# A change to a kernel

A Trainium2 kernel in raw Bass. Each change is traced through the code before it is run; then its result is given, and at the end why.

## The inputs

From the reference program:

~~~python
kernel_name = 'mk_lm_tower_d2_tok_ids512_r4_74ded7'
~~~

The reference program's inputs, by name, type and shape:

~~~text
x: int32 [32, 512]
L0_tok_W: float32 [128, 50257]
L0_tok_b: float32 [128]
L0_attn_ln1_g: float32 [128]
L0_attn_ln1_b: float32 [128]
L0_attn_Wq: float32 [128, 128]
L0_attn_bq: float32 [128]
L0_attn_Wk: float32 [128, 128]
L0_attn_bk: float32 [128]
L0_attn_Wv: float32 [128, 128]
L0_attn_bv: float32 [128]
L0_attn_Wo: float32 [128, 128]
L0_attn_bo: float32 [128]
L0_attn_ln2_g: float32 [128]
L0_attn_ln2_b: float32 [128]
L0_attn_W1: float32 [128, 512]
L0_attn_b1: float32 [512]
L0_attn_W2: float32 [512, 128]
L0_attn_b2: float32 [128]
L0_ffn_gate_w: float32 [16, 128]
L0_ffn_expert_bias: float32 [16]
L0_ffn_shared_gate_up: float32 [256, 128]
L0_ffn_shared_down: float32 [128, 128]
L0_ffn_expert_gate_up: float32 [16, 256, 128]
L0_ffn_expert_down: float32 [16, 128, 128]
L1_attn_q_w: float32 [128, 128]
L1_attn_kv_w: float32 [256, 128]
L1_ffn_gfc1_w: float32 [128, 128]
L1_ffn_gfc1_b: float32 [128]
L1_ffn_gfc2_w: float32 [8, 128]
L1_ffn_gfc2_b: float32 [8]
L1_ffn_W1: float32 [512, 128]
L1_ffn_b1: float32 [512]
L1_ffn_W2: float32 [128, 512]
L1_ffn_b2: float32 [128]
L1_ffn_ln_g: float32 [128]
L1_ffn_ln_b: float32 [128]
L1_ffn_tv_W1: float32 [8, 512, 128]
L1_ffn_tv_b1: float32 [8, 512]
L1_ffn_tv_W2: float32 [8, 128, 512]
L1_ffn_tv_b2: float32 [8, 128]
L1_ffn_tv_ln_g: float32 [8, 128]
L1_ffn_tv_ln_b: float32 [8, 128]
~~~

## The kernel

This version passes the check below. Parts that the changes do not touch are left out, as marked.

~~~python
from contextlib import ExitStack
import numpy as np
import concourse.bass as bass
from concourse import mybir
F32 = mybir.dt.float32
I32 = mybir.dt.int32
U32 = mybir.dt.uint32
ALU = mybir.AluOpType
ACT = mybir.ActivationFunctionType
AX_X = mybir.AxisListType.X
P = 128
SEQS, SEQ = 32, 512
CH = SEQ // P
HEADS, DH = 8, 16
STRIPS = 4
GROUPS = HEADS // STRIPS
VW = DH + 1
FF = 512
FB = FF // P
EXPERTS, TOP_K = 16, 3
TASKS = 8
EPS = 1e-5
DEN_MIN = 1e-6
GATE_EPS = 1e-9
MERGE = 0.03
def makers(nc, ctx):
    def sb(name, shape, dt=F32):
        return ctx.enter_context(nc.sbuf_tensor(name, shape, dt))
    def ps(name, shape):
        return ctx.enter_context(nc.psum_tensor(name, shape, F32))
    def sem(name):
        return ctx.enter_context(nc.semaphore(name))
    return sb, ps, sem
def wait_apart(engine, sem, value, passed):
    engine.wait_ge(sem, value)
    engine.sem_inc(passed, 1)
def chunk(c):
    return slice(c * P, (c + 1) * P)
def layer_norm(sb, sem, name, passed):
    return {
        "stats": [sb(f"{name}_stats{p}", [P, CH, 6]) for p in range(2)],
        "mv": [sb(f"{name}_mv{p}", [P, CH, 2]) for p in range(2)],
        "ve": [sb(f"{name}_ve{p}", [P, CH]) for p in range(2)],
        "rstd": [sb(f"{name}_rstd{p}", [P, CH]) for p in range(2)],
        "stats_done": sem(f"{name}_stats_done"),
        "mv_done": sem(f"{name}_mv_done"),
        "ve_done": sem(f"{name}_ve_done"),
        "rstd_done": sem(f"{name}_rstd_done"),
        "passed": passed,
    }
def ln_measure(dve, ln, x, n, p):
    for c in range(CH):
        last = dve.bn_stats(ln["stats"][p][:, c, :], x[:, c, :])
    last.then_inc(ln["stats_done"], 1)
    wait_apart(dve, ln["stats_done"], n + 1, ln["passed"])
    for c in range(CH):
        last = dve.bn_aggr(ln["mv"][p][:, c, :], ln["stats"][p][:, c, :])
    last.then_inc(ln["mv_done"], 1)
def ln_power(pool, ln, minus_half, n, p):
    wait_apart(pool, ln["mv_done"], n + 1, ln["passed"])
    pool.tensor_scalar(ln["ve"][p][:, :], ln["mv"][p][:, :, 1], EPS, None, ALU.add).then_inc(ln["ve_done"], 1)
    pool.wait_ge(ln["ve_done"], n + 1)
    pool.tensor_tensor(ln["rstd"][p][:, :], ln["ve"][p][:, :], minus_half, ALU.pow).then_inc(ln["rstd_done"], 1)
def ln_normalise(dve, ln, out, x, n, p):
    dve.wait_ge(ln["rstd_done"], n + 1)
    for c in range(CH):
        last = dve.tensor_scalar(out[:, c, :], x[:, c, :], ln["mv"][p][:, c, 0:1], ln["rstd"][p][:, c:c + 1],
                                 ALU.subtract, ALU.mult)
    return last
def pairs(engine):
    with engine.Fori(0, SEQS // 2) as i:
        yield [2 * i, 2 * i + 1]
def linear_attention_phase(nc, a, H, consts):
    ident, minus_half, ones_row = consts["ident"], consts["minus_half"], consts["ones_row"]
    with ExitStack() as ctx:
        sb, ps, sem = makers(nc, ctx)
        passed = consts["passed"]
        two = lambda name, shape: [sb(f"a_{name}_{p}", shape) for p in range(2)]
# ... lines 79 to 92 left out
        E = two("emb", [P, CH, P])
        X0 = two("x0", [P, CH, P])
        X1 = two("x1", [P, CH, P])
        XN = two("xn", [P, CH, P])
        HT = two("ht", [P, SEQ])
        TE = two("te", [P, SEQ])
        TK = two("tk", [P, SEQ])
        QT = two("qt", [P, SEQ])
        KT = two("kt", [P, SEQ])
        Q2 = two("q2", [P, 2, SEQ])
        KK = two("kk", [P, CH, P])
        V = two("v", [P, CH, HEADS, VW])
        S = two("s", [P, CH - 1, HEADS * VW])
        AT = two("at", [P, STRIPS, 4 * P])
        DN = two("dn", [P, 2, HEADS])
        RD = two("rd", [P, 2, HEADS])
        AN = two("an", [P, CH, P])
        ANT = two("ant", [P, SEQ])
        r1 = two("r1", [P, CH])
        t1 = two("t1", [P, CH])
        B = [ps(f"a_ps{p}", [P, 4, 512]) for p in range(2)]
        ln1, ln2 = layer_norm(sb, sem, "a_ln1", passed), layer_norm(sb, sem, "a_ln2", passed)
        loaded = sem("a_loaded")
# ... lines 116 to 132 left out
        v_ready = sem("a_v_ready")
# ... lines 134 to 140 left out
        dn_ready = [sem(f"a_dn_ready{half}") for half in range(2)]
# ... lines 142 to 157 left out
        def _(sp):
            sp.dma_start(tok_ids[:, :], a["ids"]).then_inc(loaded, 16)
            sp.dma_start(tokb[:, :], a["L0_tok_b"].rearrange("(o d) -> o d", o=1).broadcast_to([P, P]))\
              .then_inc(loaded, 16)
            sp.dma_start(posb[:, :, :], a["pos"].rearrange("(c p) d -> p c d", p=P)).then_inc(loaded, 16)
            for j, name in enumerate(("L0_attn_bq", "L0_attn_bk", "L0_attn_ln1_g", "L0_attn_ln1_b",
                                      "L0_attn_ln2_g", "L0_attn_ln2_b")):
                sp.dma_start(cols[:, j:j + 1], a[name].rearrange("(d o) -> d o", o=1)).then_inc(loaded, 16)
            for j, name in enumerate(("L0_attn_Wq", "L0_attn_Wk", "L0_attn_Wv", "L0_attn_Wo")):
                sp.dma_start(w4[:, j, :], a[name]).then_inc(loaded, 16)
            sp.dma_start(w1[:, :], a["L0_attn_W1"]).then_inc(loaded, 16)
            sp.dma_start(w2[:, :, :], a["L0_attn_W2"].rearrange("(b p) d -> p b d", p=P)).then_inc(loaded, 16)
            sp.wait_ge(loaded, 16 * 19)
# ... lines 171 to 447 left out
def expert_phase(nc, a, H, consts):
    ident, minus_half = consts["ident"], consts["minus_half"]
    LAST = EXPERTS
    UNITS = EXPERTS + 1
    with ExitStack() as ctx:
        sb, ps, sem = makers(nc, ctx)
        passed = consts["passed"]
        two = lambda name, shape, dt=F32: [sb(f"e_{name}_{p}", shape, dt) for p in range(2)]
        wgu = sb("e_wgu", [P, UNITS, 2 * P])
        wdn = sb("e_wdn", [P, UNITS, P])
# ... lines 458 to 460 left out
        XN = two("xn", [P, CH, P])
        XT = two("xt", [P, SEQ])
        EX = two("ex", [P, CH, EXPERTS])
        AF = two("af", [P, CH, EXPERTS])
        SC = two("sc", [P, CH, EXPERTS])
        T8 = two("t8", [P, CH, 8])
        I8 = two("i8", [P, CH, 8], U32)
        IF = two("if", [P, CH, 8])
        OH = two("oh", [P, CH, EXPERTS, TOP_K])
        GS = two("gs", [P, CH])
        GATE = two("gate", [P, CH, EXPERTS])
        ACC = two("acc", [P, CH, P])
        SIL = two("sil", [P, SEQ])
        HID = two("hid", [P, SEQ])
        GP = [ps(f"e_gp{p}", [P, 512]) for p in range(2)]
        UP = [ps(f"e_up{p}", [P, 512]) for p in range(2)]
        DP = [ps(f"e_dp{p}", [P, 512]) for p in range(2)]
        TP = [ps(f"e_tp{p}", [P, 512]) for p in range(2)]
        ln = layer_norm(sb, sem, "e_ln", passed)
        loaded = sem("e_loaded")
# ... lines 481 to 491 left out
        dn_ready = sem("e_dn_ready")
        acc_ready = sem("e_acc_ready")
        h_ready = sem("e_h_ready")
        LOADS = 16 * 6
        block = ctx.enter_context(nc.Block())
        @block.sync
        def _(sp):
            sp.dma_start(wr[:, :], a["L0_ffn_gate_w"]).then_inc(loaded, 16)
            sp.dma_start(ebias[:, :], a["L0_ffn_expert_bias"].rearrange("(o d) -> o d", o=1)
                         .broadcast_to([P, EXPERTS])).then_inc(loaded, 16)
            sp.dma_start(wgu[:, 0, :], a["L0_ffn_shared_gate_up"]).then_inc(loaded, 16)
            sp.dma_start(wdn[:, 0, :], a["L0_ffn_shared_down"]).then_inc(loaded, 16)
            sp.dma_start(wgu[:, 1:UNITS, :], a["L0_ffn_expert_gate_up"].rearrange("e d f -> d e f"))\
              .then_inc(loaded, 16)
            sp.dma_start(wdn[:, 1:UNITS, :], a["L0_ffn_expert_down"].rearrange("e f d -> f e d"))\
              .then_inc(loaded, 16)
            sp.wait_ge(loaded, LOADS)
        @block.gpsimd
        def _(pool):
            pool.sem_inc(h_ready, 1)
            pool.iota(iota[:, :], pattern=[[1, EXPERTS]], base=0, channel_multiplier=0,
                      allow_small_or_imprecise_dtypes=True).then_inc(iota_done, 1)
            for ns in pairs(pool):
                for p, n in enumerate(ns):
                    ln_power(pool, ln, minus_half, n, p)
                for p, n in enumerate(ns):
                    pool.wait_ge(acc_ready, n * UNITS + UNITS + 1)
                    pool.tensor_copy(H[:, bass.ds(n, 1), :],
                                     ACC[p][:, :, :].rearrange("p c d -> p (c d)").unsqueeze(1)).then_inc(h_ready, 1)
        @block.scalar
        def _(act):
            for ns in pairs(act):
                for p, n in enumerate(ns):
                    act.wait_ge(xnT_ready, n + 1)
                    act.activation(XT[p][:, :], TP[p][:, :], ACT.Copy).then_inc(xt_ready, 1)
                for p, n in enumerate(ns):
                    act.wait_ge(logit_ready, n + 1)
                    act.activation(EX[p][:, :, :], TP[p][:, 0:CH * EXPERTS].rearrange("p (c e) -> p c e", c=CH),
                                   ACT.Exp, scale=-1.0).then_inc(ex_ready, 1)
                for p, n in enumerate(ns):
                    for e in range(UNITS):
                        act.wait_ge(gu_ready, n * UNITS + e + 1)
                        act.wait_ge(hid_ready, n * UNITS + max(e - 1, 0) + 1)
                        act.activation(SIL[e % 2][:, :], GP[e % 2][:, :], ACT.Silu).then_inc(sil_ready, 1)
        @block.vector
        def _(dve):
# ... lines 538 to 541 left out
            for ns in pairs(dve):
# ... lines 543 to 550 left out
                for p, n in enumerate(ns):
                    done = [2 + 9 * p]
                    def step(ins):
                        ins.then_inc(steps, 1)
                        done[0] += 1
                        wait_apart(dve, steps, ns[0] * 10 + done[0], passed)
                    dve.wait_ge(ex_ready, n + 1)
                    step(dve.tensor_scalar(EX[p][:, :, :], EX[p][:, :, :], 1.0, None, ALU.add))
# ... lines 559 to 564 left out
                    done[0] += 1
                    wait_apart(dve, steps, ns[0] * 10 + done[0], passed)
                    for c in range(CH):
                        last = dve.max_index(I8[p][:, c, :], T8[p][:, c, :], SC[p][:, c, :])
# ... lines 569 to 575 left out
                for p, n in enumerate(ns):
                    dve.tensor_reduce(GS[p][:, :], AF[p][:, :, :], AX_X, ALU.add).then_inc(gate_steps, 1)
                    dve.wait_ge(gate_steps, n * 4 + 1)
                    dve.tensor_scalar(GS[p][:, :], GS[p][:, :], GATE_EPS, None, ALU.add).then_inc(gate_steps, 1)
                    dve.wait_ge(gate_steps, n * 4 + 2)
                    dve.reciprocal(GS[p][:, :], GS[p][:, :]).then_inc(gate_steps, 1)
# ... lines 582 to 585 left out
                for p, n in enumerate(ns):
                    def add(e):
                        dve.wait_ge(dn_ready, n * UNITS + e + 1 + 1)
                        if e == 0:
                            dve.tensor_tensor(ACC[p][:, :, :], ACC[p][:, :, :],
                                              DP[0][:, :].rearrange("p (c d) -> p c d", c=CH), ALU.add)\
                               .then_inc(acc_ready, 1)
                            return
                        dve.wait_ge(acc_ready, n * UNITS + e + 1)
                        if e == 1:
                            dve.wait_ge(gate_steps, n * 4 + 4)
                        for c in range(CH):
                            last = dve.scalar_tensor_tensor(
                                out=ACC[p][:, c, :], in0=DP[e % 2][:, chunk(c)], scalar=GATE[p][:, c, e - 1:e],
                                in1=ACC[p][:, c, :], op0=ALU.mult, op1=ALU.add)
                        last.then_inc(acc_ready, 1)
                    for e in range(UNITS):
                        dve.wait_ge(sil_ready, n * UNITS + e + 1)
                        dve.wait_ge(dn_ready, n * UNITS + max(e - 1, 0) + 1)
                        dve.tensor_tensor(HID[e % 2][:, :], SIL[e % 2][:, :], UP[e % 2][:, :], ALU.mult)\
                           .then_inc(hid_ready, 1)
                        if e:
                            add(e - 1)
                    add(LAST)
        @block.tensor
        def _(pe):
            pe.sem_inc(dn_ready, 1)
            pe.wait_ge(loaded, LOADS)
            for ns in pairs(pe):
                for p, n in enumerate(ns):
                    pe.wait_ge(xn_ready, n + 1)
                    for c in range(CH):
                        last = pe.transpose(TP[p][:, chunk(c)], XN[p][:, c, :], ident)
                    last.then_inc(xnT_ready, 1)
                for p, n in enumerate(ns):
                    pe.wait_ge(xt_ready, n + 1)
                    for c in range(CH):
                        last = pe.matmul(TP[p][:, c * EXPERTS:(c + 1) * EXPERTS], XT[p][:, chunk(c)], wr[:, :],
                                         start=(c == 0), stop=(c == CH - 1), skip_group_check=True)
                    last.then_inc(logit_ready, 1)
                for p, n in enumerate(ns):
                    def down(e):
                        pe.wait_ge(hid_ready, n * UNITS + e + 1 + 1)
                        pe.wait_ge(acc_ready, n * UNITS + max(e - 1, 0) + 1)
                        for c in range(CH):
                            last = pe.matmul(DP[e % 2][:, chunk(c)], HID[e % 2][:, chunk(c)], wdn[:, e, :],
                                             start=(c == 0), stop=(c == CH - 1), skip_group_check=True)
                        last.then_inc(dn_ready, 1)
                    for e in range(UNITS):
                        pe.wait_ge(hid_ready, n * UNITS + max(e - 1, 0) + 1)
                        pe.matmul(GP[e % 2][:, :], wgu[:, e, 0:P], XT[p][:, :], start=True, stop=True)
                        pe.matmul(UP[e % 2][:, :], wgu[:, e, P:2 * P], XT[p][:, :], start=True, stop=True)\
                          .then_inc(gu_ready, 1)
                        if e:
                            down(e - 1)
                    down(LAST)
def cross_attention_phase(nc, a, H, consts):
    ident, minus_half = consts["ident"], consts["minus_half"]
    SCALE = float(P) ** -0.5
    TILES = CH * GROUPS * STRIPS
    ROUNDS = TILES // 2
    tiles = [(c, g, i) for c in range(CH) for g in range(GROUPS) for i in range(STRIPS)]
    with ExitStack() as ctx:
        sb, ps, sem = makers(nc, ctx)
        passed = consts["passed"]
        two = lambda name, shape, dt=F32: [sb(f"c_{name}_{p}", shape, dt) for p in range(2)]
        wq = sb("c_wq", [P, HEADS, 32])
        wk = sb("c_wk", [P, HEADS, 32])
        wv = sb("c_wv", [P, P])
        one_row = sb("c_one_row", [P, 1])
        X = two("x", [P, CH, P])
        XN = two("xn", [P, CH, P])
        XT = two("xt", [P, SEQ])
        QT = two("qt", [P, GROUPS, SEQ])
        KT = two("kt", [P, GROUPS, SEQ])
        V = two("v", [P, CH, HEADS, 32])
        NM = two("nm", [P, CH, GROUPS, STRIPS, 32])
        PT = two("pt", [P, 2, SEQ])
        OS = sb("c_os", [P, GROUPS, SEQ])
        RD = sb("c_rd", [P, GROUPS, CH, STRIPS])
        AO = two("ao", [P, CH, P])
        S1 = [ps(f"c_s1_{p}", [P, 512]) for p in range(2)]
        S2 = [ps(f"c_s2_{p}", [P, 2, 512]) for p in range(2)]
        O = ps("c_o", [P, GROUPS, 512])
        ln = layer_norm(sb, sem, "c_ln", passed)
        zeroed = sem("c_zeroed")
        loaded = sem("c_loaded")
        onerow_done = sem("c_onerow_done")
        x_ready = sem("c_x_ready")
        xn_ready = sem("c_xn_ready")
        xnT_ready = sem("c_xnT_ready")
        xt_ready = sem("c_xt_ready")
        q_ps = sem("c_q_ps")
        k_ps = sem("c_k_ps")
        v_ps = sem("c_v_ps")
        q_ready = sem("c_q_ready")
        k_ready = sem("c_k_ready")
        v_ready = sem("c_v_ready")
        s1_ready = sem("c_s1_ready")
        s1_read = sem("c_s1_read")
        nmT_ready = sem("c_nmT_ready")
        qmax_ready = sem("c_qmax_ready")
        s2_ready = sem("c_s2_ready")
        pt_ready = sem("c_pt_ready")
        pv_done = sem("c_pv_done")
# ... lines 691 to 694 left out
        LOADS = 16 * 3
        def twins(engine):
            with engine.Fori(0, SEQS // 2) as i:
                yield [(2 * i, i), (2 * i + 1, i + SEQS // 2)]
        block = ctx.enter_context(nc.Block())
        @block.sync
        def _(sp):
            sp.wait_ge(zeroed, 7)
            sp.dma_start(wq[:, :, 0:DH], a["L1_attn_q_w"].rearrange("c (h d) -> c h d", h=HEADS))\
              .then_inc(loaded, 16)
            sp.dma_start(wk[:, :, 0:DH], a["L1_attn_kv_w"][:, 0:P].rearrange("c (h d) -> c h d", h=HEADS))\
              .then_inc(loaded, 16)
            sp.dma_start(wv[:, :], a["L1_attn_kv_w"][:, P:2 * P]).then_inc(loaded, 16)
            sp.wait_ge(loaded, LOADS)
        @block.gpsimd
        def _(pool):
            for t in (wq, wk, V[0], V[1]):
                pool.memset(t[:, :, :] if t in (wq, wk) else t[:, :, :, :], 0.0).then_inc(zeroed, 1)
            for t in NM:
                pool.memset(t[:, :, :, :, :], 0.0).then_inc(zeroed, 1)
            pool.memset(one_row[:, :], 0.0).then_inc(zeroed, 1)
            pool.wait_ge(zeroed, 7)
            for p in range(2):
                pool.memset(V[p][:, :, :, DH:VW], 1.0).then_inc(onerow_done, 1)
            for i in range(STRIPS):
                pool.wait_ge(onerow_done, 2 + i)
                pool.affine_select(out=one_row[:, :], in_=one_row[:, :], compare_op=ALU.not_equal, fill=1.0,
                                   base=-(32 * i + DH), pattern=[[0, 1]], channel_multiplier=1)\
                    .then_inc(onerow_done, 1)
            for ns in twins(pool):
                for p, (n, place) in enumerate(ns):
                    ln_power(pool, ln, minus_half, n, p)
        @block.scalar
        def _(act):
            act.wait_ge(onerow_done, 2 + STRIPS)
            act.activation(RD[:, 0, 0, 0:1], one_row[:, :], ACT.Exp)
            def softmax(p, n):
                for r in range(ROUNDS):
                    act.wait_ge(s2_ready, n * ROUNDS + r + 1)
                    if r >= 2:
                        act.wait_ge(pv_done, n * ROUNDS + r - 1)
                    act.activation(PT[r % 2][:, :, :], S2[r % 2][:, :, :], ACT.Exp, scale=SCALE)\
                        .then_inc(pt_ready, 1)
                act.wait_ge(pv_done, n * ROUNDS + ROUNDS)
                act.activation(OS[:, :, :], O[:, :, :], ACT.Copy).then_inc(os_ready, 1)
            for ns in twins(act):
                for p, (n, place) in enumerate(ns):
                    act.wait_ge(xnT_ready, n + 1)
                    act.activation(XT[p][:, :], S1[p][:, :], ACT.Copy).then_inc(xt_ready, 1)
                for p, (n, place) in enumerate(ns):
                    act.wait_ge(q_ps, n + 1)
                    act.activation(QT[p][:, :, :], S2[0][:, :, :], ACT.Copy).then_inc(q_ready, 1)
                    act.wait_ge(v_ps, n + 1)
                    act.activation(V[p][:, :, :, 0:DH], S1[p][:, :].rearrange("p (c h d) -> p c h d", c=CH, h=HEADS),
                                   ACT.Copy).then_inc(v_ready, 1)
                for p, (n, place) in enumerate(ns):
                    softmax(p, n)
        @block.vector
        def _(dve):
            dve.wait_ge(onerow_done, 2 + STRIPS)
            def maxima(p, n):
                for r, (c, g, i) in enumerate(tiles):
                    dve.wait_ge(s1_ready, n * TILES + r + 1)
                    dve.tensor_reduce(NM[p][:, c, g, i, DH:VW], S1[r % 2][:, :], AX_X, ALU.max, negate=True)\
                       .then_inc(s1_read, 1)
            def add_maxima(p, n):
                dve.wait_ge(nmT_ready, n + 1)
                for g in range(GROUPS):
                    last = dve.tensor_tensor(QT[p][:, g, :], QT[p][:, g, :], S1[g][:, :], ALU.add)
                last.then_inc(qmax_ready, 1)
            def finish(p, n, place):
                dve.wait_ge(oT_ready, n + 1)
                for g in range(GROUPS):
                    sums = S1[g][:, :].rearrange("p (c i v) -> p c i v", c=CH, i=STRIPS)
                    last = dve.reciprocal(RD[:, g, :, :], sums[:, :, :, DH])
                last.then_inc(rd_ready, 1)
                dve.wait_ge(rd_ready, n + 1)
                for g in range(GROUPS):
                    o = S1[g][:, :].rearrange("p (c i v) -> p c i v", c=CH, i=STRIPS)
                    out = AO[p][:, :, :].rearrange("p c (d h) -> p c h d", h=HEADS)[:, :, g * STRIPS:(g + 1) * STRIPS, :]
                    last = dve.tensor_tensor(out, o[:, :, :, 0:DH],
                                             RD[:, g, :, :].unsqueeze(3).broadcast_to([P, CH, STRIPS, DH]), ALU.mult)
                last.then_inc(ao_ready, 1)
                dve.wait_ge(ao_ready, n + 1)
                dve.tensor_tensor(H[:, bass.ds(place, 1), :], X[p][:, :, :].rearrange("p c d -> p (c d)").unsqueeze(1),
                                  AO[p][:, :, :].rearrange("p c d -> p (c d)").unsqueeze(1), ALU.add)
            for ns in twins(dve):
                for p, (n, place) in enumerate(ns):
                    x = H[:, bass.ds(place, 1), :].rearrange("p o (c d) -> p (o c) d", c=CH)
                    dve.tensor_copy(X[p][:, :, :], x).then_inc(x_ready, 1)
                    dve.wait_ge(x_ready, n + 1)
                    ln_measure(dve, ln, X[p], n, p)
                for p, (n, place) in enumerate(ns):
                    ln_normalise(dve, ln, XN[p], X[p], n, p).then_inc(xn_ready, 1)
                for p, (n, place) in enumerate(ns):
                    dve.wait_ge(k_ps, n + 1)
                    dve.tensor_scalar(KT[p][:, :, :], S2[1][:, :, :], one_row[:, :], None, ALU.add)\
                       .then_inc(k_ready, 1)
                (n0, place0), (n1, place1) = ns
                maxima(0, n0)
                add_maxima(0, n0)
                maxima(1, n1)
                add_maxima(1, n1)
                finish(0, n0, place0)
                finish(1, n1, place1)
        @block.tensor
        def _(pe):
            pe.wait_ge(loaded, LOADS)
            def score_for_max(p, n, r):
                c, g, i = tiles[r]
                strip = slice(32 * i, 32 * i + 32)
                if r >= 2:
                    pe.wait_ge(s1_read, n * TILES + r - 1)
                pe.matmul(S1[r % 2][:, :], QT[p][strip, g, chunk(c)], KT[1 - p][strip, g, :], start=True, stop=True)\
                  .then_inc(s1_ready, 1)
            def turn_maxima(p, n):
                pe.wait_ge(s1_read, n * TILES + TILES)
                for g in range(GROUPS):
                    for c in range(CH):
                        last = pe.transpose(S1[g][:, chunk(c)], NM[p][:, c, g, :, :].rearrange("p i v -> p (i v)"), ident)
                last.then_inc(nmT_ready, 1)
                pe.wait_ge(qmax_ready, n + 1)
            def scores(p, n, r):
                for j in range(2):
                    c, g, i = tiles[2 * r + j]
                    strip = slice(32 * i, 32 * i + 32)
                    last = pe.matmul(S2[r % 2][:, j, :], KT[1 - p][strip, g, chunk(c)], QT[p][strip, g, :],
                                     start=True, stop=True)
                last.then_inc(s2_ready, 1)
            def values(p, n, r):
                pe.wait_ge(pt_ready, n * ROUNDS + r + 1)
                for j in range(2):
                    c, g, i = tiles[2 * r + j]
                    strip = slice(32 * i, 32 * i + 32)
                    last = pe.matmul(O[strip, g, :], V[1 - p][:, c, g * STRIPS + i, :], PT[r % 2][:, j, :],
                                     start=(c == 0), stop=(c == CH - 1), skip_group_check=True)
                last.then_inc(pv_done, 1)
            def turn_output(p, n):
                pe.wait_ge(os_ready, n + 1)
                for g in range(GROUPS):
                    for c in range(CH):
                        last = pe.transpose(S1[g][:, chunk(c)], OS[:, g, chunk(c)], ident)
                last.then_inc(oT_ready, 1)
            for ns in twins(pe):
# ... lines 839 to 842 left out
                    last.then_inc(xnT_ready, 1)
                for p, (n, place) in enumerate(ns):
                    pe.wait_ge(xt_ready, n + 1)
                    if p:
                        pe.wait_ge(q_ready, ns[0][0] + 1)
                        pe.wait_ge(k_ready, ns[0][0] + 1)
                    for w, out, done in ((wq, S2[0], q_ps), (wk, S2[1], k_ps)):
                        for g in range(GROUPS):
                            last = pe.matmul(out[:, g, :],
                                             w[:, g * STRIPS:(g + 1) * STRIPS, :].rearrange("p i v -> p (i v)"),
                                             XT[p][:, :], start=True, stop=True)
                        last.then_inc(done, 1)
                    for c in range(CH):
                        last = pe.matmul(S1[p][:, chunk(c)], XT[p][:, chunk(c)], wv[:, :], start=(c == 0),
                                         stop=(c == CH - 1), skip_group_check=True)
                    last.then_inc(v_ps, 1)
                (n0, _), (n1, _) = ns
                for done in (q_ready, k_ready, v_ready):
                    pe.wait_ge(done, n1 + 1)
                for r in range(TILES):
                    score_for_max(0, n0, r)
                turn_maxima(0, n0)
                for r in range(ROUNDS):
                    scores(0, n0, r)
                    score_for_max(1, n1, 2 * r)
                    score_for_max(1, n1, 2 * r + 1)
                    if r:
                        values(0, n0, r - 1)
                values(0, n0, ROUNDS - 1)
                turn_maxima(1, n1)
                scores(1, n1, 0)
                turn_output(0, n0)
                for r in range(1, ROUNDS):
                    scores(1, n1, r)
                    values(1, n1, r - 1)
                values(1, n1, ROUNDS - 1)
                pe.wait_ge(ao_ready, n0 + 1)
                turn_output(1, n1)
def merged_ffn_phase(nc, a, H, out, consts):
    ident, minus_half, ones_row = consts["ident"], consts["minus_half"], consts["ones_row"]
    with ExitStack() as ctx:
        sb, ps, sem = makers(nc, ctx)
        passed = consts["passed"]
        two = lambda name, shape, dt=F32: [sb(f"f_{name}_{p}", shape, dt) for p in range(2)]
# ... lines 887 to 903 left out
        X = two("x", [P, CH, P])
        XN = two("xn", [P, CH, P])
        XT = two("xt", [P, SEQ])
        GH = two("gh", [P, SEQ])
        GS = two("gs", [P, 1])
        GM = two("gm", [P, 1])
        GR = two("gr", [P, P])
        GB = two("gb", [P, TASKS])
        GC = two("gc", [TASKS, P])
        DG = two("dg", [P, TASKS, P])
        WM1 = two("wm1", [P, FF])
        WM2 = two("wm2", [P, FB * P])
        BT = two("bt", [P, FB, TASKS])
        BS = two("bs", [P, FB])
        B1 = two("b1m", [P, FB])
        F = two("hid", [P, FB, SEQ])
        B = [ps(f"f_ps{p}", [P, 4, 512]) for p in range(2)]
        ln, ln_out = layer_norm(sb, sem, "f_ln", passed), layer_norm(sb, sem, "f_lno", passed)
        loaded = sem("f_loaded")
# ... lines 923 to 952 left out
        LOADS = 16 * 16
        block = ctx.enter_context(nc.Block())
        @block.sync
        def _(sp):
            row = lambda name: a[name].rearrange("(o d) -> o d", o=1)
            for tile, src in (
                (wg1[:, :], a["L1_ffn_gfc1_w"]),
                (wg2[:, :], a["L1_ffn_gfc2_w"]),
                (gb1[:, :], a["L1_ffn_gfc1_b"].rearrange("(d o) -> d o", o=1)),
                (gb2[:, :], row("L1_ffn_gfc2_b")),
                (tln[:, 0, :], a["L1_ffn_tv_ln_g"]),
                (tln[:, 1, :], a["L1_ffn_tv_ln_b"]),
                (ln8[:, 0, :], row("L1_ffn_ln_g").broadcast_to([TASKS, P])),
                (ln8[:, 1, :], row("L1_ffn_ln_b").broadcast_to([TASKS, P])),
                (lnp[:, 0, :], row("L1_ffn_ln_g").broadcast_to([P, P])),
                (lnp[:, 1, :], row("L1_ffn_ln_b").broadcast_to([P, P])),
                (tw1[:, :, :], a["L1_ffn_tv_W1"].rearrange("e d f -> d e f")),
                (w1[:, :], a["L1_ffn_W1"]),
                (b1[:, :], a["L1_ffn_b1"]),
                (tb1[:, :, :], a["L1_ffn_tv_b1"]),
                (b2[:, :, :], a["L1_ffn_b2"].rearrange("(o c d) -> o c d", o=1, c=1).broadcast_to([1, CH, P])),
                (tb2[:, :, :], a["L1_ffn_tv_b2"].unsqueeze(1).broadcast_to([TASKS, CH, P])),
            ):
                sp.dma_start(tile, src).then_inc(loaded, 16)
            for ns in pairs(sp):
                for p, n in enumerate(ns):
                    sp.wait_ge(out_ready, n + 1)
                    sp.dma_start(out[bass.ds(n, 1), :, :].rearrange("o (c p) d -> p (o c) d", p=P), XN[p][:, :, :])\
                      .then_inc(stored[p], 16)
            for p in range(2):
                sp.wait_ge(stored[p], SEQS * 8 + 16)
        @block.gpsimd
        def _(pool):
            pool.memset(ones[:, :], 1.0).then_inc(set_, 1)
            pool.memset(merge[:, :], MERGE).then_inc(set_, 1)
            pool.wait_ge(lnp_ready, 1)
            for ns in pairs(pool):
                for p, n in enumerate(ns):
                    ln_power(pool, ln, minus_half, n, p)
                for p, n in enumerate(ns):
                    pool.wait_ge(xn_ready, n + 1)
                    pool.tensor_tensor(X[p][:, :, :], X[p][:, :, :],
                                       lnp[:, 1, :].unsqueeze(1).broadcast_to([P, CH, P]), ALU.add)\
                        .then_inc(xb_ready, 1)
                for p, n in enumerate(ns):
                    ln_power(pool, ln_out, minus_half, n, p)
        @block.scalar
        def _(act):
            act.dma_start(tw2[:, :, :, :], a["L1_ffn_tv_W2"].rearrange("e (b p) d -> p e b d", p=P))\
               .then_inc(loaded, 16)
            act.dma_start(w2[:, :].rearrange("p (b d) -> p b d", b=FB), a["L1_ffn_W2"].rearrange("(b p) d -> p b d", p=P))\
               .then_inc(loaded, 16)
            act.wait_ge(loaded, LOADS + 32)
            for ns in pairs(act):
                for p, n in enumerate(ns):
                    act.wait_ge(xnT_ready, n + 1)
                    act.activation(XT[p][:, :], B[p][:, 0, :], ACT.Copy).then_inc(xt_ready, 1)
                for p, n in enumerate(ns):
                    act.wait_ge(gh_ps, n + 1)
                    act.activation(GH[p][:, :], B[p][:, 1, :], ACT.Relu, bias=gb1[:, :], accum_out=GS[p][:, :])\
                       .then_inc(gs_ready, 1)
                for p, n in enumerate(ns):
                    act.wait_ge(g_ps, n + 1)
                    act.activation(GB[p][:, :], B[p][:, 1, 0:TASKS], ACT.Copy).then_inc(gb_ready, 1)
                    act.activation(GC[p][:, :], B[p][0:TASKS, 1, P:2 * P], ACT.Copy).then_inc(gc_ready, 1)
                for p, n in enumerate(ns):
                    act.wait_ge(gb_ready, n + 1)
                    for e in range(TASKS):
                        last = act.activation(DG[p][:, e, :], ident, ACT.Copy, scale=GB[p][:, e:e + 1])
                    last.then_inc(dg_ready, 1)
                for p, n in enumerate(ns):
                    act.wait_ge(b1_steps, n * 3 + 3)
                    for fb in range(0, FB, 2):
                        act.wait_ge(hid_ready, n * FB + fb + 1)
                        act.activation(F[p][:, fb, :], B[p][:, fb, :], ACT.Relu, bias=B1[p][:, fb:fb + 1])\
                           .then_inc(relu_act, 1)
# ... lines 1029 to 1143 left out
TRANSPOSED = ("L0_ffn_gate_w", "L0_ffn_shared_gate_up", "L0_ffn_shared_down", "L0_ffn_expert_gate_up",
              "L0_ffn_expert_down", "L1_attn_q_w", "L1_attn_kv_w", "L1_ffn_gfc1_w", "L1_ffn_gfc2_w",
              "L1_ffn_W1", "L1_ffn_W2", "L1_ffn_tv_W1", "L1_ffn_tv_W2")
IN_COLUMNS = ("L0_attn_b1", "L1_ffn_b1")
def build(nc, a, out):
    with ExitStack() as ctx:
        sb, ps, sem = makers(nc, ctx)
        passed = sem("waits_passed")
        H = sb("H", [P, SEQS, SEQ])
        ident = sb("ident", [P, P])
# ... lines 1154 to 1159 left out
            def _(pool):
                pool.memset(ident[:, :], 0.0).then_inc(set_, 1)
                pool.memset(half[:, :], -0.5).then_inc(set_, 1)
                pool.memset(ones[:, :], 1.0).then_inc(set_, 1)
                pool.wait_ge(set_, 3)
                pool.affine_select(out=ident[:, :], in_=ident[:, :], compare_op=ALU.not_equal, fill=1.0, base=0,
                                   pattern=[[-1, P]], channel_multiplier=1).then_inc(ident_done, 1)
                pool.wait_ge(ident_done, 1)
# ... lines 1168 to 1173 left out
def positions():
    pos = np.arange(1, SEQ + 1, dtype=np.float32)[:, None]
    i = np.arange(P)
    exponent = np.where(i % 2 == 0, i, i + 1).astype(np.float32) / np.float32(P)
    angle = pos / np.power(np.float32(10000.0), exponent)
    return np.where(i % 2 == 0, np.cos(angle), np.sin(angle)).astype(np.float32)
def kernel(**inputs):
# ... lines 1181 to 1194 left out
    a = {k[3:]: nc.dram_tensor(k, v.shape, mybir.dt.from_np(v.dtype), kind="ExternalInput").ap()
         for k, v in arrays.items()}
    out = nc.dram_tensor("out_0", (SEQS, SEQ, P), F32, kind="ExternalOutput").ap()
# ... lines 1198 to 1201 left out
~~~

## The check

Each version is built for the chip and then run in the instruction-level simulator with its race detector on. The run must end, and the outputs must be finite and agree with the reference within bounds. A version can fail by a data race, a semaphore race, a deadlock, NaN or inf, wrong values, a read of memory that it has not written, or a refusal by the build. The simulator fills memory that was never written with NaN and refuses most reads of bytes that still belong to an earlier tile. The race detector takes semaphore waits and drains, with what follows from them, as order. Queue order serves between TensorE's matmuls and transposes, except in the row-tile case below; on another engine it does not order a compute instruction's write after an earlier compute instruction's read, whatever the distance. It also counts as data races, when nothing orders them, two engines on one PSUM bank and 32-partition quadrant, reads included; two matmuls from different row tiles of one tiling mode into one bank and quadrant; and two Pool instructions in which different Q7 cores both read or both write the same 16 partitions, the cores being counted from each operand's start partition. A wait on an engine's compute instruction covers its earlier compute instructions. Most reads of SBUF or PSUM bytes last written under another tensor's name are refused, padding included.

## Change 1, to the kernel above

~~~diff
--- before.py
+++ after.py
@@ -4,6 +4,7 @@
 from concourse import mybir
 F32 = mybir.dt.float32
 I32 = mybir.dt.int32
+BF16 = mybir.dt.bfloat16
 U32 = mybir.dt.uint32
 ALU = mybir.AluOpType
 ACT = mybir.ActivationFunctionType
@@ -471,7 +472,7 @@
         GATE = two("gate", [P, CH, EXPERTS])
         ACC = two("acc", [P, CH, P])
         SIL = two("sil", [P, SEQ])
-        HID = two("hid", [P, SEQ])
+        HID = [sb(f"e_hid_{j}", [P, SEQ]) for j in range(3)]
         GP = [ps(f"e_gp{p}", [P, 512]) for p in range(2)]
         UP = [ps(f"e_up{p}", [P, 512]) for p in range(2)]
         DP = [ps(f"e_dp{p}", [P, 512]) for p in range(2)]
@@ -601,11 +602,12 @@
                         last.then_inc(acc_ready, 1)
                     for e in range(UNITS):
                         dve.wait_ge(sil_ready, n * UNITS + e + 1)
-                        dve.wait_ge(dn_ready, n * UNITS + max(e - 1, 0) + 1)
-                        dve.tensor_tensor(HID[e % 2][:, :], SIL[e % 2][:, :], UP[e % 2][:, :], ALU.mult)\
+                        dve.wait_ge(dn_ready, n * UNITS + max(e - 2, 0) + 1)
+                        dve.tensor_tensor(HID[e % 3][:, :], SIL[e % 2][:, :], UP[e % 2][:, :], ALU.mult)\
                            .then_inc(hid_ready, 1)
-                        if e:
-                            add(e - 1)
+                        if e >= 2:
+                            add(e - 2)
+                    add(LAST - 1)
                     add(LAST)
         @block.tensor
         def _(pe):
@@ -628,7 +630,7 @@
                         pe.wait_ge(hid_ready, n * UNITS + e + 1 + 1)
                         pe.wait_ge(acc_ready, n * UNITS + max(e - 1, 0) + 1)
                         for c in range(CH):
-                            last = pe.matmul(DP[e % 2][:, chunk(c)], HID[e % 2][:, chunk(c)], wdn[:, e, :],
+                            last = pe.matmul(DP[e % 2][:, chunk(c)], HID[e % 3][:, chunk(c)], wdn[:, e, :],
                                              start=(c == 0), stop=(c == CH - 1), skip_group_check=True)
                         last.then_inc(dn_ready, 1)
                     for e in range(UNITS):
@@ -636,30 +638,39 @@
                         pe.matmul(GP[e % 2][:, :], wgu[:, e, 0:P], XT[p][:, :], start=True, stop=True)
                         pe.matmul(UP[e % 2][:, :], wgu[:, e, P:2 * P], XT[p][:, :], start=True, stop=True)\
                           .then_inc(gu_ready, 1)
-                        if e:
-                            down(e - 1)
+                        if e >= 2:
+                            down(e - 2)
+                    down(LAST - 1)
                     down(LAST)
 def cross_attention_phase(nc, a, H, consts):
     ident, minus_half = consts["ident"], consts["minus_half"]
     SCALE = float(P) ** -0.5
     TILES = CH * GROUPS * STRIPS
     ROUNDS = TILES // 2
+    PARTS = 3
+    Q_PARTS, K_PARTS = (0, 0, 1, 0, 2, 1), (0, 1, 0, 2, 0, 1)
+    ROWS = DH * len(Q_PARTS)
+    LEAD = 8
     tiles = [(c, g, i) for c in range(CH) for g in range(GROUPS) for i in range(STRIPS)]
     with ExitStack() as ctx:
         sb, ps, sem = makers(nc, ctx)
         passed = consts["passed"]
         two = lambda name, shape, dt=F32: [sb(f"c_{name}_{p}", shape, dt) for p in range(2)]
-        wq = sb("c_wq", [P, HEADS, 32])
-        wk = sb("c_wk", [P, HEADS, 32])
+        wq = sb("c_wq", [P, P])
+        wk = sb("c_wk", [P, P])
         wv = sb("c_wv", [P, P])
-        one_row = sb("c_one_row", [P, 1])
         X = two("x", [P, CH, P])
         XN = two("xn", [P, CH, P])
         XT = two("xt", [P, SEQ])
-        QT = two("qt", [P, GROUPS, SEQ])
-        KT = two("kt", [P, GROUPS, SEQ])
+        SPLIT = two("split", [P, 2, PARTS, SEQ], BF16)
+        R1 = two("r1", [P, 2, SEQ])
+        QS = two("qs", [P, HEADS, SEQ], BF16)
+        KS = two("ks", [P, HEADS, SEQ], BF16)
+        MF = two("mf", [HEADS, SEQ])
+        MR = two("mr", [HEADS, SEQ])
+        MS = two("ms", [HEADS, PARTS, SEQ], BF16)
         V = two("v", [P, CH, HEADS, 32])
-        NM = two("nm", [P, CH, GROUPS, STRIPS, 32])
+        NM = two("nm", [P, CH, HEADS])
         PT = two("pt", [P, 2, SEQ])
         OS = sb("c_os", [P, GROUPS, SEQ])
         RD = sb("c_rd", [P, GROUPS, CH, STRIPS])
@@ -668,23 +679,31 @@
         S2 = [ps(f"c_s2_{p}", [P, 2, 512]) for p in range(2)]
         O = ps("c_o", [P, GROUPS, 512])
         ln = layer_norm(sb, sem, "c_ln", passed)
+        split_dram = [nc.dram_tensor(f"c_split_dram{p}", (P, 2, PARTS, SEQ), BF16).ap() for p in range(2)]
+        max_dram = [nc.dram_tensor(f"c_max_dram{p}", (HEADS, PARTS, SEQ), BF16).ap() for p in range(2)]
         zeroed = sem("c_zeroed")
         loaded = sem("c_loaded")
-        onerow_done = sem("c_onerow_done")
+        ones_set = sem("c_ones_set")
         x_ready = sem("c_x_ready")
         xn_ready = sem("c_xn_ready")
         xnT_ready = sem("c_xnT_ready")
         xt_ready = sem("c_xt_ready")
-        q_ps = sem("c_q_ps")
-        k_ps = sem("c_k_ps")
+        qk_ps = sem("c_qk_ps")
         v_ps = sem("c_v_ps")
-        q_ready = sem("c_q_ready")
-        k_ready = sem("c_k_ready")
+        part1_ready = sem("c_part1_ready")
+        rest_ready = sem("c_rest_ready")
+        part2_ready = sem("c_part2_ready")
+        part3_ready = sem("c_part3_ready")
         v_ready = sem("c_v_ready")
+        to_dram = [sem(f"c_to_dram{p}") for p in range(2)]
+        from_dram = [sem(f"c_from_dram{p}") for p in range(2)]
+        STACKED = 16 * 2 * len(Q_PARTS)
+        BACK = STACKED + 16
+        mf_ready = sem("c_mf_ready")
+        m_steps = sem("c_m_steps")
         s1_ready = sem("c_s1_ready")
         s1_read = sem("c_s1_read")
         nmT_ready = sem("c_nmT_ready")
-        qmax_ready = sem("c_qmax_ready")
         s2_ready = sem("c_s2_ready")
         pt_ready = sem("c_pt_ready")
         pv_done = sem("c_pv_done")
@@ -699,35 +718,52 @@
         block = ctx.enter_context(nc.Block())
         @block.sync
         def _(sp):
-            sp.wait_ge(zeroed, 7)
-            sp.dma_start(wq[:, :, 0:DH], a["L1_attn_q_w"].rearrange("c (h d) -> c h d", h=HEADS))\
-              .then_inc(loaded, 16)
-            sp.dma_start(wk[:, :, 0:DH], a["L1_attn_kv_w"][:, 0:P].rearrange("c (h d) -> c h d", h=HEADS))\
-              .then_inc(loaded, 16)
+            sp.dma_start(wq[:, :], a["L1_attn_q_w"]).then_inc(loaded, 16)
+            sp.dma_start(wk[:, :], a["L1_attn_kv_w"][:, 0:P]).then_inc(loaded, 16)
             sp.dma_start(wv[:, :], a["L1_attn_kv_w"][:, P:2 * P]).then_inc(loaded, 16)
             sp.wait_ge(loaded, LOADS)
+            for ns in twins(sp):
+                for p, (n, place) in enumerate(ns):
+                    sp.wait_ge(part3_ready, n + 1)
+                    sp.dma_start(split_dram[p], SPLIT[p][:, :, :, :]).then_inc(to_dram[p], 16)
+                for p, (n, place) in enumerate(ns):
+                    sp.wait_ge(to_dram[p], 16 * ns[0][0] + 16)
+                    for stack, qk, parts in ((QS, 0, Q_PARTS), (KS, 1, K_PARTS)):
+                        for b, part in enumerate(parts):
+                            sp.dma_start(stack[p][DH * b:DH * (b + 1), :, :],
+                                         split_dram[p][:, qk, part, :].rearrange("(h d) n -> d h n", h=HEADS))\
+                              .then_inc(from_dram[p], 16)
+                for p, (n, place) in enumerate(ns):
+                    sp.wait_ge(m_steps, n * 4 + 4)
+                    sp.dma_start(max_dram[p], MS[p][:, :, :]).then_inc(to_dram[p], 16)
+                    sp.wait_ge(to_dram[p], 16 * ns[0][0] + 32)
+                    sp.dma_start(QS[p][ROWS:ROWS + PARTS, :, :], max_dram[p].rearrange("h j n -> j h n"))\
+                      .then_inc(from_dram[p], 16)
         @block.gpsimd
         def _(pool):
-            for t in (wq, wk, V[0], V[1]):
-                pool.memset(t[:, :, :] if t in (wq, wk) else t[:, :, :, :], 0.0).then_inc(zeroed, 1)
-            for t in NM:
-                pool.memset(t[:, :, :, :, :], 0.0).then_inc(zeroed, 1)
-            pool.memset(one_row[:, :], 0.0).then_inc(zeroed, 1)
-            pool.wait_ge(zeroed, 7)
             for p in range(2):
-                pool.memset(V[p][:, :, :, DH:VW], 1.0).then_inc(onerow_done, 1)
-            for i in range(STRIPS):
-                pool.wait_ge(onerow_done, 2 + i)
-                pool.affine_select(out=one_row[:, :], in_=one_row[:, :], compare_op=ALU.not_equal, fill=1.0,
-                                   base=-(32 * i + DH), pattern=[[0, 1]], channel_multiplier=1)\
-                    .then_inc(onerow_done, 1)
+                pool.memset(V[p][:, :, :, :], 0.0).then_inc(zeroed, 1)
+            for p in range(2):
+                pool.wait_ge(zeroed, 1 + p)
+                pool.memset(V[p][:, :, :, DH:VW], 1.0).then_inc(ones_set, 1)
             for ns in twins(pool):
                 for p, (n, place) in enumerate(ns):
                     ln_power(pool, ln, minus_half, n, p)
+                for p, (n, place) in enumerate(ns):
+                    pool.wait_ge(part2_ready, n + 1)
+                    pool.tensor_tensor(SPLIT[p][:, :, 2, :], R1[p][:, :, :], SPLIT[p][:, :, 1, :], ALU.subtract)\
+                        .then_inc(part3_ready, 1)
         @block.scalar
         def _(act):
-            act.wait_ge(onerow_done, 2 + STRIPS)
-            act.activation(RD[:, 0, 0, 0:1], one_row[:, :], ACT.Exp)
+            act.wait_ge(ones_set, 4)
+            act.activation(RD[:, 0, 0, 0:1], ident[:, 0:1], ACT.Exp)
+            def split_maxima(p, n):
+                act.wait_ge(nmT_ready, n + 1)
+                act.activation(MF[p][:, :], S1[0][0:HEADS, :], ACT.Copy).then_inc(mf_ready, 1)
+                act.wait_ge(mf_ready, n + 1)
+                act.activation(MS[p][:, 0, :], MF[p][:, :], ACT.Copy).then_inc(m_steps, 1)
+                act.wait_ge(m_steps, n * 4 + 2)
+                act.activation(MS[p][:, 1, :], MR[p][:, :], ACT.Copy).then_inc(m_steps, 1)
             def softmax(p, n):
                 for r in range(ROUNDS):
                     act.wait_ge(s2_ready, n * ROUNDS + r + 1)
@@ -742,26 +778,33 @@
                     act.wait_ge(xnT_ready, n + 1)
                     act.activation(XT[p][:, :], S1[p][:, :], ACT.Copy).then_inc(xt_ready, 1)
                 for p, (n, place) in enumerate(ns):
-                    act.wait_ge(q_ps, n + 1)
-                    act.activation(QT[p][:, :, :], S2[0][:, :, :], ACT.Copy).then_inc(q_ready, 1)
+                    act.wait_ge(qk_ps, n + 1)
+                    act.activation(SPLIT[p][:, :, 0, :], S2[p][:, :, :], ACT.Copy).then_inc(part1_ready, 1)
+                    act.wait_ge(rest_ready, n + 1)
+                    act.activation(SPLIT[p][:, :, 1, :], R1[p][:, :, :], ACT.Copy).then_inc(part2_ready, 1)
+                for p, (n, place) in enumerate(ns):
                     act.wait_ge(v_ps, n + 1)
                     act.activation(V[p][:, :, :, 0:DH], S1[p][:, :].rearrange("p (c h d) -> p c h d", c=CH, h=HEADS),
                                    ACT.Copy).then_inc(v_ready, 1)
-                for p, (n, place) in enumerate(ns):
-                    softmax(p, n)
+                (n0, _), (n1, _) = ns
+                split_maxima(0, n0)
+                softmax(0, n0)
+                split_maxima(1, n1)
+                softmax(1, n1)
         @block.vector
         def _(dve):
-            dve.wait_ge(onerow_done, 2 + STRIPS)
+            for p in range(2):
+                dve.memset(KS[p][ROWS:ROWS + PARTS, :, :], 1.0).then_inc(ones_set, 1)
             def maxima(p, n):
                 for r, (c, g, i) in enumerate(tiles):
                     dve.wait_ge(s1_ready, n * TILES + r + 1)
-                    dve.tensor_reduce(NM[p][:, c, g, i, DH:VW], S1[r % 2][:, :], AX_X, ALU.max, negate=True)\
+                    dve.tensor_reduce(NM[p][:, c, g * STRIPS + i:g * STRIPS + i + 1], S1[r % 2][:, :], AX_X, ALU.max, negate=True)\
                        .then_inc(s1_read, 1)
-            def add_maxima(p, n):
-                dve.wait_ge(nmT_ready, n + 1)
-                for g in range(GROUPS):
-                    last = dve.tensor_tensor(QT[p][:, g, :], QT[p][:, g, :], S1[g][:, :], ALU.add)
-                last.then_inc(qmax_ready, 1)
+            def split_maxima(p, n):
+                dve.wait_ge(m_steps, n * 4 + 1)
+                dve.tensor_tensor(MR[p][:, :], MF[p][:, :], MS[p][:, 0, :], ALU.subtract).then_inc(m_steps, 1)
+                dve.wait_ge(m_steps, n * 4 + 3)
+                dve.tensor_tensor(MS[p][:, 2, :], MR[p][:, :], MS[p][:, 1, :], ALU.subtract).then_inc(m_steps, 1)
             def finish(p, n, place):
                 dve.wait_ge(oT_ready, n + 1)
                 for g in range(GROUPS):
@@ -787,14 +830,14 @@
                 for p, (n, place) in enumerate(ns):
                     ln_normalise(dve, ln, XN[p], X[p], n, p).then_inc(xn_ready, 1)
                 for p, (n, place) in enumerate(ns):
-                    dve.wait_ge(k_ps, n + 1)
-                    dve.tensor_scalar(KT[p][:, :, :], S2[1][:, :, :], one_row[:, :], None, ALU.add)\
-                       .then_inc(k_ready, 1)
+                    dve.wait_ge(part1_ready, n + 1)
+                    dve.tensor_tensor(R1[p][:, :, :], S2[p][:, :, :], SPLIT[p][:, :, 0, :], ALU.subtract)\
+                       .then_inc(rest_ready, 1)
                 (n0, place0), (n1, place1) = ns
                 maxima(0, n0)
-                add_maxima(0, n0)
+                split_maxima(0, n0)
                 maxima(1, n1)
-                add_maxima(1, n1)
+                split_maxima(1, n1)
                 finish(0, n0, place0)
                 finish(1, n1, place1)
         @block.tensor
@@ -802,23 +845,22 @@
             pe.wait_ge(loaded, LOADS)
             def score_for_max(p, n, r):
                 c, g, i = tiles[r]
-                strip = slice(32 * i, 32 * i + 32)
+                h = g * STRIPS + i
                 if r >= 2:
                     pe.wait_ge(s1_read, n * TILES + r - 1)
-                pe.matmul(S1[r % 2][:, :], QT[p][strip, g, chunk(c)], KT[1 - p][strip, g, :], start=True, stop=True)\
+                pe.matmul(S1[r % 2][:, :], QS[p][0:ROWS, h, chunk(c)], KS[1 - p][0:ROWS, h, :], start=True, stop=True)\
                   .then_inc(s1_ready, 1)
             def turn_maxima(p, n):
-                pe.wait_ge(s1_read, n * TILES + TILES)
-                for g in range(GROUPS):
-                    for c in range(CH):
-                        last = pe.transpose(S1[g][:, chunk(c)], NM[p][:, c, g, :, :].rearrange("p i v -> p (i v)"), ident)
+                pe.wait_ge(s1_read, (n + 1) * TILES)
+                for c in range(CH):
+                    last = pe.transpose(S1[0][0:HEADS, chunk(c)], NM[p][:, c, :], ident)
                 last.then_inc(nmT_ready, 1)
-                pe.wait_ge(qmax_ready, n + 1)
+                pe.wait_ge(mf_ready, n + 1)
             def scores(p, n, r):
                 for j in range(2):
                     c, g, i = tiles[2 * r + j]
-                    strip = slice(32 * i, 32 * i + 32)
-                    last = pe.matmul(S2[r % 2][:, j, :], KT[1 - p][strip, g, chunk(c)], QT[p][strip, g, :],
+                    h = g * STRIPS + i
+                    last = pe.matmul(S2[r % 2][:, j, :], KS[1 - p][0:ROWS + PARTS, h, chunk(c)], QS[p][0:ROWS + PARTS, h, :],
                                      start=True, stop=True)
                 last.then_inc(s2_ready, 1)
             def values(p, n, r):
@@ -843,38 +885,37 @@
                     last.then_inc(xnT_ready, 1)
                 for p, (n, place) in enumerate(ns):
                     pe.wait_ge(xt_ready, n + 1)
-                    if p:
-                        pe.wait_ge(q_ready, ns[0][0] + 1)
-                        pe.wait_ge(k_ready, ns[0][0] + 1)
-                    for w, out, done in ((wq, S2[0], q_ps), (wk, S2[1], k_ps)):
-                        for g in range(GROUPS):
-                            last = pe.matmul(out[:, g, :],
-                                             w[:, g * STRIPS:(g + 1) * STRIPS, :].rearrange("p i v -> p (i v)"),
-                                             XT[p][:, :], start=True, stop=True)
-                        last.then_inc(done, 1)
+                    pe.matmul(S2[p][:, 0, :], wq[:, :], XT[p][:, :], start=True, stop=True)
+                    pe.matmul(S2[p][:, 1, :], wk[:, :], XT[p][:, :], start=True, stop=True).then_inc(qk_ps, 1)
                     for c in range(CH):
                         last = pe.matmul(S1[p][:, chunk(c)], XT[p][:, chunk(c)], wv[:, :], start=(c == 0),
                                          stop=(c == CH - 1), skip_group_check=True)
                     last.then_inc(v_ps, 1)
                 (n0, _), (n1, _) = ns
-                for done in (q_ready, k_ready, v_ready):
-                    pe.wait_ge(done, n1 + 1)
+                pe.wait_ge(v_ready, n1 + 1)
+                pe.wait_ge(rest_ready, n1 + 1)
+                for p in range(2):
+                    pe.wait_ge(from_dram[p], n0 * (BACK // 2) + STACKED)
                 for r in range(TILES):
                     score_for_max(0, n0, r)
                 turn_maxima(0, n0)
+                for r in range(LEAD):
+                    score_for_max(1, n1, r)
+                pe.wait_ge(from_dram[0], n0 * (BACK // 2) + BACK)
                 for r in range(ROUNDS):
                     scores(0, n0, r)
-                    score_for_max(1, n1, 2 * r)
-                    score_for_max(1, n1, 2 * r + 1)
+                    for t in range(LEAD + 2 * r, min(LEAD + 2 * r + 2, TILES)):
+                        score_for_max(1, n1, t)
                     if r:
                         values(0, n0, r - 1)
                 values(0, n0, ROUNDS - 1)
                 turn_maxima(1, n1)
-                scores(1, n1, 0)
                 turn_output(0, n0)
-                for r in range(1, ROUNDS):
+                pe.wait_ge(from_dram[1], n0 * (BACK // 2) + BACK)
+                for r in range(ROUNDS):
                     scores(1, n1, r)
-                    values(1, n1, r - 1)
+                    if r:
+                        values(1, n1, r - 1)
                 values(1, n1, ROUNDS - 1)
                 pe.wait_ge(ao_ready, n0 + 1)
                 turn_output(1, n1)
~~~

### Trace

1. Hunks in order.
- `BF16` is added.
- Expert phase: `HID` becomes three [P, 512] buffers. The vector wait on `dn_ready` moves from e-1 to e-2. `add` and `down` lag by two, with `LAST - 1` and `LAST` as tail.
- Cross phase tiles: `wq`/`wk` are [P, P]. New are `SPLIT`, `R1`, `QS`, `KS`, `MF`, `MR`, `MS`. `NM` shrinks. `one_row`, `QT`, `KT` go.
- New DRAM `split_dram`, `max_dram`, and semaphores `ones_set`, `qk_ps`, `part1_ready`, `rest_ready`, `part2_ready`, `part3_ready`, `to_dram`, `from_dram`, `mf_ready`, `m_steps`.
- SP gets a loop of DMAs. Pool computes part 2. ACT and DVE split Q/K and the maxima.
- PE uses K=96 and K=99 operands, `S2[p]` for Q/K, and `LEAD = 8`.

2. Expert counts, U=17. `hid_ready`, `dn_ready` and `acc_ready` carry an offset of one; `pe.sem_inc(dn_ready, 1)` shows one of them, and the initial increments of the other two are in left-out lines. Does `HID[e % 3]` get overwritten early? The wait `n * UNITS + max(e - 2, 0) + 1` at e=3 is nU+2, so down(0), the last reader of slot 0, is done. At e=16 it is nU+15: downs 0..13 are done, and slot 1 was last read by down(13). At e=0, 1, 2 it is nU+1: all downs of the previous sequence. Closed.

3. `DP` and deadlock there. PE at e=2 waits `hid_ready` nU+2 (HID0), issues gu(2), then down(0). DVE issues HID2 needing `dn_ready` at only nU+1, then add(0), needing nU+2. HID3 needs down(0), already sent. down(2) waits `acc_ready` nU+2, which is add(0), and add(0) comes before HID3. In the tail, down(15) needs HID15 and adds 0..13; down(16) needs adds 0..14; DVE does add(14), add(15), add(16). PE never waits on something DVE puts after a wait on PE. GP, UP and SIL keep their waits on HID e-2.

4. Cross-phase space, bytes per partition: weights 1536, X/XN/XT 12288, SPLIT 12288, R1 8192, QS+KS 32768, MF+MR 8192, MS 6144, V 8192, NM 256, PT 8192, OS 4096, RD 128, AO 4096, ln 320, giving 106688. With H at 65536 the sum is 172224 plus small constants, well under 208 KiB. PSUM is 2+4+2 = 8 banks, unchanged.

5. Is the arithmetic kept? `wq` column h*16+d gives row h*16+d of `S2[p][:, 0, :]`. ACT writes bf16(x), DVE forms x minus that, ACT writes the second part, Pool the third. The pairs (0,0),(0,1),(1,0),(0,2),(2,0),(1,1) hold all products above roughly fp32 rounding. `"(h d) n -> d h n"` places d on partitions 16b..16b+15 and h outer, matching `QS[p][0:ROWS, h, ...]`. Rows 96..98 of Q hold the three parts of the negated maximum and those of K hold 1.0, so the K=99 product is score minus maximum. `MF` partition is h = 4g+i, as `NM` column h says.

6. Legality. The engine start partitions are 0 and 96; KS memset covers 96..98. DMA starts at 16b are not engine accesses. No bf16 goes to PSUM; the PSUM reads are fp32. `R1` has one PSUM input. Pool touches SBUF only. The SP DMAs do not cast: those of the loop are all bf16 to bf16. The transpose of [128, 8] gives [8, 128] in fp32. Matmuls are K=96/99 from partition 0, so the row strips of the old scores vanish. `ident[:, 0:1]` slices a value used elsewhere as an operand; its build lines are partly left out.

7. First reads. Rows 0..95 of QS/KS: PE waits `from_dram[p]` at 2i*104+192; twelve DMAs give 192. Rows 96..98 of QS: BACK=208, the thirteenth. The total per pair is 208 and n0*104 = 208i, so i=0, i=7 and i=15 agree (last wait 3328). KS ones: DVE memsets precede its `xn_ready`, on which PE waits in left-out lines; independently `ones_set` 4 is awaited by ACT before `v_ready`. V columns 17..31 are zeroed by Pool, and ACT's wait covers them. NM has all 32 columns written by 32 tiles. Closed.

8. Can a different increment meet a DMA wait? The thirteenth `from_dram` DMA follows `m_steps` n*4+4, which follows PE's maxima and so PE's STACKED waits. Next pair's twelve follow `part3_ready`, through ACT's `qk_ps`, hence after both BACK waits. `to_dram[p]`: 32i+16, then 32i+32, never two in flight. No ambiguous full count is found.

9. `m_steps` goes ACT 1, DVE 2, ACT 3, DVE 4. Might ACT's 5 come before DVE's 4? `nmT_ready` for n1 needs `s1_read` of all n1 tiles, and DVE does maxima(1) after split_maxima(0). Ordered.

10. Reuse across pairs. SPLIT is rewritten after `qk_ps` of the next pair; PE had waited for the stacks, whose DMAs followed `to_dram`. `split_dram` and `max_dram` are covered by the same chain. QS/KS DMAs follow `part3_ready`, after every earlier PE matmul. MS is rewritten after `nmT_ready`, behind BACK. MR's and MF's readers lie behind `m_steps` waits and SP's chain. R1's Pool reader lies behind `part3_ready`.

11. PSUM. ACT then DVE read `S2[p]` via `part1_ready`; PE's first scores wait `rest_ready` n1+1. `S1[0]` is transposed into after `s1_read` (n+1)*32, read by ACT, and PE waits `mf_ready`. turn_output(0) follows that too. Scores r reuses `S2[r % 2]` after values(r-2) waited `pt_ready`. For n1, values(0, 15) has waited for the last Exp. O and OS keep `os_ready` and `pv_done`.

12. Deadlock in the new order. LEAD scores 0..7 of n1 need DVE's maxima(1), behind split_maxima(0), which needs ACT only; ACT is there after `mf_ready`. The round r=0 adds 8, 9; r=11 adds 30, 31; r=12 on adds none: 32 in all. ACT reaches split_maxima(1) after softmax(0), whose last `pv_done` precedes turn_maxima(1). SP then sends the maximum before PE's BACK wait on `from_dram[1]`. No cycle.

13. Pool start: `zeroed` >= 1+p is met by its own in-order memsets, V0 first; all operands begin at partition 0, so the same core owns the same partitions.

14. Weighing: no fault was found. The riskiest new access is the DMA write and PE read of `QS[p][96:99]`, closed by `pe.wait_ge(from_dram[...], n0 * (BACK // 2) + BACK)`. What remains is unseen builder behaviour. The forecast is that the version passes.

Verdict before the run: it passes the check (chance of passing: 84 in 100).

### Result

The version passed the check.

## Why change 1 passed

A near version failed with a data race:

~~~text
RaceCondition: Serialization hazard (Pool instruction with Q7 core 6 writing SBUF partitions 96-111 then Pool instruction with Q7 core 0 writing SBUF partitions 96-111): the earlier instruction is Pool instruction #540 and engine Pool is only synchronized with Pool instructions through #538 when the current instruction issues; two Q7 cores both reading, or both writing, the same 16 SBUF partitions at the same time can corrupt data and hang the Pool engine (seen on trn2 hardware). Make the Pool engine wait for the earlier instruction's completion before it issues the current one.
Earlier instruction:
[cut]
~~~

From that version to this one (the hunks that bear on the fault; 10 others are left out):

~~~diff
--- before.py
+++ after.py
@@ -751,5 +747,4 @@
                 pool.wait_ge(zeroed, 1 + p)
                 pool.memset(V[p][:, :, :, DH:VW], 1.0).then_inc(ones_set, 1)
-                pool.memset(KS[p][ROWS:ROWS + PARTS, :, :], 1.0).then_inc(ones_set, 1)
             for ns in twins(pool):
                 for p, (n, place) in enumerate(ns):
@@ -799,4 +794,6 @@
         @block.vector
         def _(dve):
+            for p in range(2):
+                dve.memset(KS[p][ROWS:ROWS + PARTS, :, :], 1.0).then_inc(ones_set, 1)
             def maxima(p, n):
                 for r, (c, g, i) in enumerate(tiles):
~~~

The easiest place to break is the constant 1.0 in rows 96 to 98 of `KS`. This version writes it on the vector engine: `dve.memset(KS[p][ROWS:ROWS + PARTS, :, :], 1.0).then_inc(ones_set, 1)`. The near version issued the same memset on Pool, directly after `pool.memset(V[p][:, :, :, DH:VW], 1.0)`, with no wait between them.

The message states the deciding rule: two Q7 cores must not both write the same 16 partitions at once. Cores are counted from the operand's start partition. A `V` memset starts at 0, so core 6 writes 96-111. The `KS` memset starts at 96, so core 0 writes there. The earlier instruction is likely one of the `V` memsets, since the message is cut before naming it. Different tensors do not help, because the clash concerns partitions.

The Pool operands printed for this phase now all start at partition 0, so each core keeps its own partitions. The move keeps the count: two Pool and two vector increments still meet `act.wait_ge(ones_set, 4)`. The tensor engine's read is ordered by `pe.wait_ge(rest_ready, n1 + 1)`, since vector increments `rest_ready` after its memsets and a wait covers earlier instructions.

The trace in hindsight. The forecast was right. Step 13 decided it: "all operands begin at partition 0, so the same core owns the same partitions". Step 7 gave the order of the `KS` ones. Step 14 named the `QS` rows as riskiest and did not link the vector memset to the Pool rule.

Step 6 is false in "The engine start partitions are 0 and 96": `O[strip, g, :]` also starts at 32 and 64. Nothing else in step 6 needs those words. Its "Matmuls are K=96/99 from partition 0" holds for the score matmuls only: the projections and `values` contract over all 128 partitions.

Step 3 is false as worded in "PE never waits on something DVE puts after a wait on PE": down(3) waits for HID3, which the vector engine issues after add(0) has waited for down(0). What holds is that each such wait is on an earlier down, so no cycle forms.

The recounts agree: 106688 and 172224 bytes, last `from_dram` wait 3328, 32 lead and loop tiles, `dn_ready` nU+15 at e=16.

Step 2 rested on unseen initial increments of `hid_ready` and `acc_ready`, step 6 partly on the left-out `ident` lines; the pass settles both for the check. A chip run is not run.

To carry over. When a setup memset covers only high partitions, check which engine issues it. On Pool, count the Q7 cores from its start partition and look for a completion wait after neighbouring Pool instructions that start elsewhere.
